# A change to a kernel

A Trainium2 kernel in raw Bass. Each change is traced through the code before it is run; then its result is given, and at the end why.

## The kernel

This version passes the check below. Parts that the changes do not touch are left out, as marked.

~~~python
from contextlib import ExitStack
import concourse.bass as bass
from concourse import mybir
F32 = mybir.dt.float32
BF16 = mybir.dt.bfloat16
F16 = mybir.dt.float16
I32 = mybir.dt.int32
U32 = mybir.dt.uint32
ALU = mybir.AluOpType
ACT = mybir.ActivationFunctionType
AXX = mybir.AxisListType.X
P = 128
MASKED = -1e30
EPS_BN = 1e-5
EPS_POST = 1e-5
EPS_FFN = 1e-6
RSQRT_GUESS = float(0x5F3759DF)
RSQRT_OPS = 14
class Progress:
    def __init__(self, eng, sem):
        self.eng, self.sem, self.base, self.n = eng, sem, 0, 0
    def did(self, ins):
        ins.then_inc(self.sem, 1)
        self.n += 1
    def settle(self):
        self.eng.wait_ge(self.sem, self.base + self.n)
def wait(eng, sem, value):
    if isinstance(value, int) and value <= 0:
        return
    eng.wait_ge(sem, value)
def run_steps(eng, step, total, unroll, front, back, progress=None, per_step=0):
    loops = (total - front - back) // unroll
    for k in range(front):
        step(k, k % unroll, k // unroll, k)
    if loops:
        start = progress.n if progress else 0
        with eng.Fori(0, loops) as i:
            if progress:
                progress.base = eng.snap(i * (unroll * per_step))
            for j in range(front, front + unroll):
                step(eng.snap(i * unroll + j), j % unroll, eng.snap(i + j // unroll), None)
            if progress:
                assert progress.n - start == unroll * per_step, (progress.n - start, unroll * per_step)
        if progress:
            progress.base, progress.n = 0, start + loops * unroll * per_step
    for k in range(front + loops * unroll, total):
        step(k, k % unroll, k // unroll, k)
def build(nc, x, w_attn, w_proj, la_a, la_b, lp_a, lp_b, gamma, beta, r_ls, r_lb, r_w, r_b,
          e_ls, e_lb, w1, b1, w2, b2, out):
    NB, T, C = x.shape
    E, H, _ = w1.shape
    R = la_a.shape[1]
    HC = H // P
    NTOK = NB * T
    NT = NTOK // P
    TPB = T // P
    CAP = NTOK + P
    DUMMY = E * CAP
    NB0 = 22
    NG = 2 * E
    NTILE = 2 * NT + NG
    NTILE0 = 2 * NB0 * TPB + E
    assert NTILE % 4 == 0 and NTILE <= 2 * P and NTILE - NTILE0 >= 2 * NB0
    assert C == P and TPB == 2
    queue = nc.dram_tensor("queue", [DUMMY + NG * P, P], F32, kind="Internal").ap()
    yrows = nc.dram_tensor("yrows", [NTILE * P, P], F32, kind="Internal").ap()
    with ExitStack() as ctx:
        def sb(name, shape, dt=F32):
            return ctx.enter_context(nc.sbuf_tensor(name, shape, dt))
        def sem(name):
            return ctx.enter_context(nc.semaphore(name))
        bank = [ctx.enter_context(nc.psum_tensor(f"bank{i}", [P, 512], F32)) for i in range(8)]
        xT = sb("xT", [P, NTOK])
        x_all = sb("x_all", [P, NT, P])
        w1T = sb("w1T", [P, E, H])
        w2T = sb("w2T", [P, E, HC, P])
        b2_bc = sb("b2_bc", [P, E, P])
        oh_all = sb("oh_all", [P, NT, 2, E])
        pos_all = sb("pos_all", [P, NT, 2], I32)
        gates = sb("gates", [P, NT, 2])
        ypos = sb("ypos", [P, NT, 2], I32)
        late_used = [0]
        def late(shape):
            n, at = 1, late_used[0]
            for d in shape[1:]:
                n *= d
            late_used[0] += n
            assert late_used[0] <= NTOK
            names = "abcd"[:len(shape) - 1]
            return xT[:, at:at + n].rearrange(f"p ({' '.join(names)}) -> p {' '.join(names)}",
                                              **dict(zip(names, shape[1:])))
        ident = sb("ident", [P, P])
        ident_b = sb("ident_b", [P, P], BF16)
        mask_b = sb("mask_b", [P, P], BF16)
        before = sb("before", [P, P], F16)
        not_before = sb("not_before", [P, P], F16)
        ones_h = sb("ones_h", [P, P], F16)
        ones = sb("ones", [P, P])
        ones_b = sb("ones_b", [P, P], BF16)
        zeros = sb("zeros", [P, P])
        inv_c = sb("inv_c", [1, P])
        iota_e = sb("iota_e", [P, E])
        ebase = sb("ebase", [P, E])
        one_col = sb("one_col", [P, 1])
        s_const, s_par, s_go = sem("s_const"), sem("s_par"), sem("s_go")
        s_pe, s_dve, s_act, s_pool = sem("s_pe"), sem("s_dve"), sem("s_act"), sem("s_pool")
        CH, RING = 4, 4
        NCH = NT // CH
        xin = sb("xin", [P, RING, CH, 132])
        s_xin = [sem(f"s_xin{i}") for i in range(RING)]
        s_t1, s_cp1 = sem("s_t1"), sem("s_cp1")
        s_ev = [sem("s_ev_act"), sem("s_ev_dve")]
        x_chunks = x.rearrange("b t c -> (b t) c").rearrange("(n j p) c -> n p j c", j=CH, p=P)
        wa = sb("wa", [P, 3, P])
# ... lines 115 to 134 left out
        MT = sb("MT", [P, P])
# ... lines 136 to 142 left out
        RW = sb("RW", [P, E])
# ... lines 144 to 152 left out
        U = 4
# ... lines 154 to 172 left out
        (s_xts, s_z, s_v, s_zs, s_vs, s_sc, s_mx, s_p, s_pt, s_pts, s_y, s_xh, s_xht, s_xhts,
         s_lg, s_oh, s_rk, s_pos, s_vv, s_ln, s_rr, s_yr, s_lr) = [sem(n) for n in (
            "s_xts", "s_z", "s_v", "s_zs", "s_vs", "s_sc", "s_mx", "s_p", "s_pt", "s_pts", "s_y", "s_xh",
            "s_xht", "s_xhts", "s_lg", "s_oh", "s_rk", "s_pos", "s_vv", "s_ln", "s_rr", "s_yr", "s_lr")]
        s_scat = [sem(f"s_scat{i}") for i in range(U)]
        n0_h = sb("n0_h", [P, E], F16)
        n_all = sb("n_all", [P, E])
# ... lines 180 to 190 left out
        tab_p = sb("tab_p", [P, 2, 2])
        tab = sb("tab", [1, 2, NTILE], I32)
        tab_row, tab_e = tab[:, 0, :], tab[:, 1, :]
        ends_i = sb("ends_i", [1, E], I32)
        ohs = late([P, NT * 2, E])
        yf = sb("yf", [P, NT * 2])
        gd = sb("gd", [P, NT])
        gsum = sb("gsum", [P, NT])
        s_n0, s_tot, s_tabp, s_tabt, s_tab, s_pad, s_padd, s_zero, s_gd, s_ge = [sem(n) for n in (
            "s_n0", "s_tot", "s_tabp", "s_tabt", "s_tab", "s_pad", "s_padd", "s_zero", "s_gd", "s_ge")]
        s_ypos = sem("s_ypos")
        XR = 4
        xg = late([P, XR, P])
        xgT = late([P, 2, P])
        w1c = late([P, XR, H])
        hs = late([P, 2, HC, P])
        ysb = late([P, XR, P])
        s_xg = [sem(f"s_xg{i}") for i in range(XR)]
        s_yo = [sem(f"s_yo{i}") for i in range(XR)]
        s_gt, s_gts, s_w1s, s_h, s_hs, s_yy, s_ys = [sem(n) for n in (
            "s_gt", "s_gts", "s_w1s", "s_h", "s_hs", "s_yy", "s_ys")]
        gy = late([P, U, TPB, 2, P])
        yidx = sb("yidx", [P, U, TPB, 2], I32)
        st7, mv7 = sb("st7", [P, TPB, 6]), sb("mv7", [P, TPB, 2])
        neg_mv = sb("neg_mv", [P, NT, 2])
        eps_col = sb("eps_col", [P, 1])
        ln7, r7 = sb("ln7", [P, 2, TPB]), sb("r7", [P, 2, TPB])
        sh7 = sb("sh7", [P, 2, TPB])
        ln70, r70, sh70 = [sb(n, [P, NB0 * TPB]) for n in ("ln70", "r70", "sh70")]
        s_sh70 = sem("s_sh70")
        s_yi, s_comb, s_mv, s_ln7, s_r7, s_sh7, s_os, s_out = [sem(n) for n in (
            "s_yi", "s_comb", "s_mv", "s_ln7", "s_r7", "s_sh7", "s_os", "s_out")]
        s_gy = [sem(f"s_gy{i}") for i in range(U)]
        N_PARAM = 14
        s_own_dve, s_own_pool = sem("s_own_dve"), sem("s_own_pool")
        def own_wait(eng, s_own):
            eng.sem_inc(s_own, 1)
        out_v = out.rearrange("b (j p) c -> b p j c", p=P)
        s_x1 = sem("s_x1")
        zero_col = sb("zero_col", [P, 1])
        def x_row(b, t):
            return x_all[:, bass.ds(b * TPB + t, 1), :].rearrange("p a c -> p (a c)")
        block = ctx.enter_context(nc.Block())
        @block.sync
        def _(sp):
            def load_chunk(c, slot):
                sp.dma_start(xin[:, slot, :, 0:P], x_chunks[c]).then_inc(s_xin[slot], 16)
            for c in range(RING):
                load_chunk(c, c)
            with nc.allow_non_contiguous_dma(reason="small parameters, transposed"):
                for dst, src in ((wa[:], w_attn.rearrange("(i a) c -> i a c", a=3)), (wp[:], w_proj),
                                 (aA[:], la_a), (aB[:], la_b), (pA[:], lp_a), (pB[:], lp_b),
                                 (gb[:, 0, :], gamma.rearrange("(a p) -> p a", p=P)),
                                 (gb[:, 1, :], beta.rearrange("(a p) -> p a", p=P)),
                                 (rls[:], r_ls.unsqueeze(1)), (rlb[:], r_lb.unsqueeze(1)),
                                 (rb[:], r_b.unsqueeze(0)), (rwT[:], r_w.rearrange("e d -> d e")),
                                 (els[:], e_ls.rearrange("e d -> d e")), (elb[:], e_lb.rearrange("e d -> d e"))):
                    sp.dma_start(dst, src).then_inc(s_par, 16)
            sp.dma_start(b2_bc[:], b2.partition_broadcast(P)).then_inc(s_go, 16)
            with sp.Fori(1, NCH // RING) as i:
                for j in range(RING):
                    sp.wait_ge(s_t1, i * RING + (j - RING + 1))
                    sp.wait_ge(s_cp1, i * RING + (j - RING + 1))
                    load_chunk(i * RING + j, j)
            wait(sp, s_const, 1)
            sp.dma_start(queue[DUMMY:DUMMY + NG * P, :].rearrange("(a p) c -> p a c", p=P),
                         zeros[:, :].unsqueeze(1).to_broadcast([P, NG, P])).then_inc(s_zero, 16)
            def load_expert(e, slot):
                wait(sp, s_w2t, e - 1)
                wait(sp, s_w1f, e - 1)
                sp.dma_start(w1n[:, slot], w1[e].rearrange("(k p) d -> p k d", p=P)).then_inc(s_w[slot], 16)
                sp.dma_start(w2n[:, slot], w2[e]).then_inc(s_w[slot], 16)
                sp.dma_start(b1r[:, slot], b1[e].unsqueeze(0)).then_inc(s_w[slot], 16)
            for e in range(2):
                load_expert(e, e)
# ... lines 266 to 269 left out
            for e in range(E):
                end = sp.value_load(ends_i[0:1, e:e + 1], min_val=e * CAP, max_val=e * CAP + NTOK)
                sp.dma_start(queue[bass.ds(end, P), :], zeros[:]).then_inc(s_padd, 16)
            for q in range(U):
# ... lines 274 to 276 left out
            sp.wait_ge(s_tab, 1)
            def load_rows(j, slot):
                wait(sp, s_gt, j - XR + 1)
                row = sp.value_load(tab_row[0:1, bass.ds(j, 1)], min_val=0, max_val=DUMMY + (NG - 1) * P)
                sp.dma_start(xg[:, slot], queue[bass.ds(row, P), :]).then_inc(s_xg[slot], 16)
            run_steps(sp, lambda k, slot, use, known: load_rows(k, slot), NTILE, XR, XR, 0)
            with sp.Fori(0, NB) as b:
                sp.wait_ge(s_os, b + 1)
                sp.dma_start(out_v[b], x_all[:, bass.ds(b * TPB, TPB), :]).then_inc(s_out, 16)
            sp.wait_ge(s_out, 16 * NB)
        @block.gpsimd
        def _(pool):
            pg = Progress(pool, s_pool)
            pg.did(pool.memset(ones[:], 1.0))
            pg.did(pool.memset(ones_b[:], 1.0))
            pg.did(pool.memset(ones_h[:], 1.0))
            pg.did(pool.memset(cv3[:], 0.0))
            pg.did(pool.iota(base_h[:], [[0, TPB], [CAP // P, E]], base=0, channel_multiplier=0,
                             allow_small_or_imprecise_dtypes=True))
            pg.did(pool.memset(zeros[:], 0.0))
            pg.did(pool.memset(inv_c[:], 1.0 / C))
            pg.did(pool.memset(one_col[:], 1.0))
            pg.did(pool.memset(zero_col[:], 0.0))
            for s in range(RING):
                pg.did(pool.memset(xin[:, s, :, P:P + 1], 1.0))
            pg.did(pool.memset(mask_b[:], 0.0))
            pg.did(pool.iota(iota_e[:], [[1, E]], base=0, channel_multiplier=0, allow_small_or_imprecise_dtypes=True))
            pg.did(pool.iota(g_iota[:], [[1, NG + 1]], base=0, channel_multiplier=0, allow_small_or_imprecise_dtypes=True))
            pg.did(pool.iota(look[:, 1, 0:NG], [[0, 2], [1, E]], base=0, channel_multiplier=0,
                             allow_small_or_imprecise_dtypes=True))
            pg.did(pool.memset(look[:, 1, NG:NG + 1], E - 1.0))
            pg.did(pool.memset(eps_col[:], EPS_POST))
            pg.did(pool.iota(j_iota[:], [[P, 2]], base=0, channel_multiplier=1, allow_small_or_imprecise_dtypes=True))
            pg.did(pool.iota(base_g[:, 0, :], [[CAP, E]], base=0, channel_multiplier=0, allow_small_or_imprecise_dtypes=True))
            pg.did(pool.iota(ebase[:], [[CAP, E]], base=0, channel_multiplier=0, allow_small_or_imprecise_dtypes=True))
            pg.settle()
            pg.did(pool.affine_select(out=ident[:], in_=ones[:], pattern=[[-1, P]], compare_op=ALU.is_equal,
                                      fill=0.0, base=0, channel_multiplier=1))
            pg.did(pool.affine_select(out=ident_b[:], in_=ones_b[:], pattern=[[-1, P]], compare_op=ALU.is_equal,
                                      fill=0.0, base=0, channel_multiplier=1))
            pg.did(pool.affine_select(out=mask_b[:], in_=mask_b[:], pattern=[[-1, P]], compare_op=ALU.is_ge,
                                      fill=MASKED, base=0, channel_multiplier=1))
            pg.did(pool.affine_select(out=before[:], in_=ones_h[:], pattern=[[1, P]], compare_op=ALU.is_gt,
                                      fill=0.0, base=0, channel_multiplier=-1))
            pg.did(pool.affine_select(out=not_before[:], in_=ones_h[:], pattern=[[-1, P]], compare_op=ALU.is_ge,
                                      fill=0.0, base=0, channel_multiplier=1))
            pg.settle()
            pool.sem_inc(s_const, 1)
            with pool.Fori(0, NCH // RING) as i:
                for j in range(RING):
                    pool.wait_ge(s_xin[j], i * 16 + 16)
                    pool.tensor_copy(x_all[:, bass.ds(i * (RING * CH) + j * CH, CH), :],
                                     xin[:, j, :, 0:P]).then_inc(s_cp1, 1)
            def scatter_step(b, q, use, known):
                wait(pool, s_pos, b + 1)
                own_wait(pool, s_own_pool)
                for t in range(TPB):
                    for c in range(2):
                        pool.indirect_dma_start(
                            out=queue, out_offset=bass.IndirectOffsetOnAxis(pos_i[:, q, t, c:c + 1], 0),
                            in_=xh[:, q, t, :], in_offset=None).then_inc(s_scat[q], 16)
            run_steps(pool, scatter_step, NB, U, 0, 0)
            def gather_step(b, r, n_tiles):
                wait(pool, s_comb, b - U + 1)
                pool.tensor_copy(yidx[:, r], ypos[:, bass.ds(b * TPB, TPB), :]).then_inc(s_yi, 1)
                wait(pool, s_yi, b + 1)
                own_wait(pool, s_own_pool)
                for t in range(TPB):
                    for c in range(2):
                        pool.indirect_dma_start(
                            out=gy[:, r, t, c, :], out_offset=None, in_=yrows[0:n_tiles * P, :],
                            in_offset=bass.IndirectOffsetOnAxis(yidx[:, r, t, c:c + 1], 0)).then_inc(s_gy[r], 16)
            for first, last, n_tiles in ((0, NB0, NTILE0), (NB0, NB, NTILE)):
                for q in range(XR):
                    pool.wait_ge(s_yo[q], 16 * len(range(q, n_tiles, XR)))
                if first == 0:
                    pool.wait_ge(s_ypos, 1)
                run_steps(pool, lambda n, q, use, known: gather_step(n + first, (q + first) % U, n_tiles),
                          last - first, U, U if first == 0 else 0, 0)
        s_fold_pe, s_fold_dve = sem("s_fold_pe"), sem("s_fold_dve")
        @block.tensor
        def _(pe):
# ... lines 359 to 361 left out
            def gram_zero(start):
                return mm(gram, zeros[:], xin[:, 0, 0, 0:P + 1], start=start, stop=not start)
            pe.wait_ge(s_xin[0], 16)
            gram_zero(True)
            def chunk_step(k, q, use, known):
                pe.wait_ge(s_xin[q], use * 16 + 16)
                wait(pe, s_ev[q % 2], use * 2 + q // 2)
                for t in range(CH):
                    tr(bank[q % 2][:, t * P:(t + 1) * P], xin[:, q, t, 0:P], ident[:])
                for t in range(CH):
                    last = mm(gram, xin[:, q, t, 0:P], xin[:, q, t, 0:P + 1], start=False, stop=False)
                last.then_inc(s_t1, 1)
            run_steps(pe, chunk_step, NCH, RING, RING, 0)
            gram_zero(False)
            def round_opens(r):
                wait(pe, s_fold_dve, r)
# ... lines 378 to 404 left out
            mm(bank[3][:, 2 * P:2 * P + E], rl_bc[:], rwT[:], start=True, stop=False)
            mm(bank[3][:, 2 * P:2 * P + E], inv_c[:], rb[:], start=False, stop=True).then_inc(s_fold_pe, 1)
            round_opens(5)
            def expert_step(e, q, use, known):
                pe.wait_ge(s_w[q], use * 48 + 48)
                wait(pe, s_w1c, e - 1)
                wait(pe, s_w2c, e - 1)
# ... lines 412 to 420 left out
                mm(bank[4 + q][:], l_bc[:, q, :], w1raw[:, q, :], start=True, stop=False)
                mm(bank[4 + q][:], inv_c[:], b1r[:, q, :], start=False, stop=True).then_inc(s_w1f, 1)
            run_steps(pe, expert_step, E, 2, 2, 0)
            pe.wait_ge(s_w2c, E)
# ... lines 425 to 428 left out
            def add(t, weights, m, **kw):
                return mm(bank[7][:, t * E:(t + 1) * E], weights[:], m, skip_group_check=True, **kw)
            mm(tally, ones_h[:], base_h[:].rearrange("p t e -> p (t e)"), start=True, stop=False,
               skip_group_check=True)
            def rank_rest(s):
                for t in range(TPB):
                    add(t, not_before, m_sum[:, s, t, :], start=False, stop=False)
                return add(0, ones_h, m_sum[:, s, 1, :], start=False, stop=False)
            def z_and_v(b, s, q):
                pe.wait_ge(s_xts, b + 1)
                wait(pe, s_zs, b)
                mm(bank[0][:, 0:T], MT[:], xTs[:, s, :], start=True, stop=True).then_inc(s_z, 1)
                wait(pe, s_vs, b)
                for t in range(TPB):
                    o = bank[1][:, t * P:(t + 1) * P]
                    mm(o, ones_b[:], cv3[:], start=True, stop=False)
                    last = mm(o, xTs[:, s, t * P:(t + 1) * P], wvvT[:], start=False, stop=True)
                last.then_inc(s_v, 1)
            def scores(b, s):
                pe.wait_ge(s_zs, b + 1)
                wait(pe, s_p, b - 1)
                sc = bank[2 + s]
                mm(sc[:, 0:P], ident_b[:], mask_b[:], start=True, stop=False)
                mm(sc[:, 0:P], zT[:, s, 0:P], xTs[:, s, 0:P], start=False, stop=True)
                mm(sc[:, P:2 * P], zT[:, s, P:T], xTs[:, s, 0:P], start=True, stop=True)
                mm(sc[:, 2 * P:3 * P], ident_b[:], mask_b[:], start=True, stop=False)
                mm(sc[:, 2 * P:3 * P], zT[:, s, P:T], xTs[:, s, P:T], start=False, stop=True).then_inc(s_sc, 1)
            def attend_step(k, q, use, known):
                has = {d: known is None or 0 <= known - d < NB for d in (-1, 1, 3, 4)}
                if known == 0:
# ... lines 459 to 478 left out
                if has[1]:
# ... lines 480 to 485 left out
                    mm(bank[5][:, 0:P], prT[:, s, 0, :], v0, start=True, stop=True)
                    mm(bank[5][:, P:T], prT[:, s, 1, :], v0, start=True, stop=False)
                    mm(bank[5][:, P:T], prT[:, s, 2, :], v1, start=False, stop=True).then_inc(s_y, 1)
                if has[3]:
                    b, s = k - 3, (q - 3) % 2
# ... lines 491 to 496 left out
                if has[4]:
                    b, s = k - 4, q % 2
                    pe.wait_ge(s_oh, b + 1)
                    wait(pe, s_pos, b)
                    if known is None or known > 4:
                        rank_rest(1 - s)
                    add(0, before, m_sum[:, s, 0, :], start=False, stop=False)
                    add(1, ones_h, m_sum[:, s, 0, :], start=False, stop=False)
                    add(1, before, m_sum[:, s, 1, :], start=False, stop=False).then_inc(s_rk, 1)
            run_steps(pe, attend_step, NB + 4, U, 5, 4)
            pe.wait_ge(s_n0, 1)
            mm(bank[4][:, 0:E], ones_h[:], n0_h[:], start=True, stop=True)
            pe.wait_ge(s_pos, NB)
            rank_rest((NB - 1) % 2).then_inc(s_tot, 1)
            pe.wait_ge(s_tabp, 1)
            for kind in range(2):
                for h in range(2):
                    last = mm(bank[4][0:1, (kind * 2 + h) * P:(kind * 2 + h + 1) * P], tab_p[:, h, kind:kind + 1],
                              ident[:], start=True, stop=True)
            last.then_inc(s_tabt, 1)
            pe.wait_ge(s_tab, 1)
            def ffn_step(k, q, use, known):
                if known is None or known >= 2:
                    e = pe.value_load(tab_e[0:1, bass.ds(k - 2, 1)], min_val=0, max_val=E - 1)
                if known is None or known < NTILE:
                    pe.wait_ge(s_xg[q], use * 16 + 16)
                    wait(pe, s_gts, k - 1)
                    tr(bank[q % 2][:, 0:P], xg[:, q, :], ident[:]).then_inc(s_gt, 1)
                if known is None or 0 <= known - 1 < NTILE:
                    j, s = k - 1, (q - 1) % 2
                    pe.wait_ge(s_gts, j + 1)
                    pe.wait_ge(s_w1s, j + 1)
                    wait(pe, s_hs, j - 1)
                    for h in range(HC):
                        last = mm(bank[2 + s][:, h * P:(h + 1) * P], w1c[:, (q - 1) % XR, h * P:(h + 1) * P], xgT[:, s, :],
                                  start=True, stop=True)
                    last.then_inc(s_h, 1)
                if known is None or 0 <= known - 2 < NTILE:
                    j, s = k - 2, q % 2
                    pe.wait_ge(s_hs, j + 1)
                    wait(pe, s_ys, j - 1)
                    for h in range(HC):
                        last = mm(bank[4 + s][:, 0:P], hs[:, s, h, :],
                                  w2T[:, bass.ds(e, 1), h, :].rearrange("p a d -> p (a d)"),
                                  start=(h == 0), stop=(h == HC - 1))
                    last.then_inc(s_yy, 1)
            run_steps(pe, ffn_step, NTILE + 2, XR, 4, 2)
        @block.scalar
        def _(act):
            def cp(out_, in_, bias=0.0):
                return act.activation(out_, in_, ACT.Identity, bias=bias)
            act.wait_ge(s_const, 1)
            with act.Fori(0, NCH // 2) as i:
                act.wait_ge(s_t1, i * 2 + 1)
                cp(xT[:, bass.ds(i * (2 * CH * P), CH * P)], bank[0][:]).then_inc(s_ev[0], 1)
            def expert_step(e, q, use, known):
                act.wait_ge(s_w1t, e + 1)
                wait(act, s_w1o, e - 1)
                cp(w1raw[:, q, :], bank[q][:]).then_inc(s_w1c, 1)
                act.wait_ge(s_w2t, e + 1)
                cp(w2T[:, bass.ds(e, 1), :, :].rearrange("p a h d -> p (a h d)"), bank[2 + q][:]).then_inc(s_w2c, 1)
            run_steps(act, expert_step, E, 2, 2, 0)
            act.preload_act_table_set("natural_log_exp_and_others")
            for h in range(2):
                act.wait_ge(s_ev[h], NCH // 2)
            act.wait_ge(s_fold_dve, 5)
            def copy_xT(b, s):
                wait(act, s_sc, b - 1)
                cp(xTs[:, s, :], xT[:, bass.ds(b * T, T)]).then_inc(s_xts, 1)
            def copy_z_v(b, q):
                act.wait_ge(s_z, b + 1)
                wait(act, s_sc, b - 1)
                cp(zT[:, q % 2, :], bank[0][:, 0:T], bias=u_z[:]).then_inc(s_zs, 1)
                act.wait_ge(s_v, b + 1)
                wait(act, s_y, b - U + 1)
                cp(vs[:, q % U].rearrange("p t c -> p (t c)"), bank[1][:, 0:T]).then_inc(s_vs, 1)
            def attend_step(k, q, use, known):
                has = {d: known is None or 0 <= known - d < NB for d in (-2, -1, 0, 1, 2, 3)}
                if known == 0:
                    copy_xT(0, 0)
                    copy_xT(1, 1)
                    copy_z_v(0, 0)
                if has[0]:
# ... lines 580 to 582 left out
                    wait(act, s_yr, b - U + 1)
                    act.activation(pr[:, s, 0, :], bank[2 + s][:, 0:P], ACT.Exp, bias=nmax[:, s, 0:1],
                                   accum_out=rsum[:, q % U, 0:1])
                    act.activation(pr[:, s, 1:3, :].rearrange("p t c -> p (t c)"), bank[2 + s][:, P:3 * P], ACT.Exp,
                                   bias=nmax[:, s, 1:2], accum_out=rsum[:, q % U, 1:2]).then_inc(s_p, 1)
                if has[1]:
                    b, s = k - 1, (q - 1) % 2
                    act.wait_ge(s_pt, b + 1)
                    wait(act, s_y, b - 1)
                    cp(prT[:, s].rearrange("p t c -> p (t c)"), bank[4][:, 0:3 * P]).then_inc(s_pts, 1)
                if has[-1]:
                    copy_z_v(k + 1, q + 1)
                if has[3]:
                    b, s = k - 3, (q - 3) % 2
                    act.wait_ge(s_xht, b + 1)
                    wait(act, s_lg, b - 1)
                    cp(xhT[:, s].rearrange("p t c -> p (t c)"), bank[6][:, 0:T], bias=one_col[:]).then_inc(s_xhts, 1)
                if has[-2]:
                    copy_xT(k + 2, q % 2)
                if has[3]:
                    for t in range(TPB):
                        last = act.activation(x_row(k - 3, t), x_row(k - 3, t), ACT.Identity, bias=zero_col[:],
                                              scale=rr_all[:, bass.ds(k - 3, 1), 0, t])
                    last.then_inc(s_x1, 1)
                if has[2]:
                    b, s = k - 2, q % 2
                    act.wait_ge(s_vv, b + 1)
                    act.activation(lnv[:, s], vv[:, s], ACT.Ln).then_inc(s_ln, 1)
                    act.wait_ge(s_ln, b + 1)
                    act.activation(rr_all[:, bass.ds(b, 1), :, :].rearrange("p a n t -> p (a n) t"), lnv[:, s], ACT.Exp,
                                   scale=-0.5).then_inc(s_rr, 1)
            run_steps(act, attend_step, NB + 3, U, 5, 3)
            act.wait_ge(s_gd, 1)
            act.activation(gates[:, :, 1], gd[:], ACT.Exp).then_inc(s_ge, 1)
            def ffn_step(k, q, use, known):
                if known is None or known < NTILE:
                    act.wait_ge(s_gt, k + 1)
                    wait(act, s_h, k - 1)
                    cp(xgT[:, q % 2, :], bank[q % 2][:, 0:P], bias=one_col[:]).then_inc(s_gts, 1)
                if known is None or 0 <= known - 1 < NTILE:
                    j, s = k - 1, (q - 1) % 2
                    act.wait_ge(s_h, j + 1)
                    wait(act, s_yy, j - 1)
                    act.activation(hs[:, s].rearrange("p h t -> p (h t)"), bank[2 + s][:], ACT.Gelu).then_inc(s_hs, 1)
                if known is None or 0 <= known - 3:
                    j, slot = k - 3, (q - 3) % XR
                    act.wait_ge(s_ys, j + 1)
                    act.dma_start(yrows[bass.ds(j * P, P), :], ysb[:, slot]).then_inc(s_yo[slot], 16)
            run_steps(act, ffn_step, NTILE + 3, XR, XR, 3)
            act.preload_act_table_set("natural_log_exp_and_others")
            def rsqrt_act(out_, ln_, neg_var, done):
                act.activation(ln_, neg_var, ACT.Ln, bias=eps_col[:], scale=-1.0).then_inc(s_ln7, 1)
                act.wait_ge(s_ln7, done + 1)
                act.activation(out_, ln_, ACT.Exp, scale=-0.5).then_inc(s_r7, 1)
            def norm(b, t, scale, shift):
                return act.activation(x_row(b, t), x_row(b, t), ACT.Identity, bias=shift, scale=scale)
            act.wait_ge(s_mv, NB0)
            rsqrt_act(r70[:], ln70[:], neg_mv[:, 0:NB0 * TPB, 1], 0)
            act.wait_ge(s_sh70, 1)
            with act.Fori(0, NB0) as b:
                for t in range(TPB):
                    tile = bass.ds(b * TPB + t, 1)
                    last = norm(b, t, r70[:, tile], sh70[:, tile])
                last.then_inc(s_os, 1)
            def norm_step(n, s, use, known):
                b = n + NB0
                mine = neg_mv[:, bass.ds(b * TPB, TPB), :]
# ... lines 650 to 652 left out
                for t in range(TPB):
                    last = act.activation(sh7[:, s, t:t + 1], mine[:, t, 0:1], ACT.Identity, bias=zero_col[:],
                                          scale=r7[:, s, t:t + 1])
                last.then_inc(s_sh7, 1)
# ... lines 657 to 659 left out
                last.then_inc(s_os, 1)
            run_steps(act, norm_step, NB - NB0, 2, 0, 0)
        @block.vector
        def _(v):
            pg = Progress(v, s_dve)
            def op(ins):
                pg.did(ins)
            def rsqrt(out_, in_, t_i, t_f):
                op(v.tensor_scalar(t_i, in_.bitcast(I32), 1, None, ALU.logical_shift_right))
# ... lines 669 to 751 left out
            v.sem_inc(s_fold_dve, 1)
            def expert_step(e, q, use, known):
                wait(v, s_w1f, e - 1)
                v.tensor_scalar(l_bc[:, q, :], ones[:], el_d[:, bass.ds(e, 1)], None, ALU.mult).then_inc(s_lbc, 1)
                v.wait_ge(s_w1f, e + 1)
                v.scalar_tensor_tensor(out=w1T[:, bass.ds(e, 1), :].rearrange("p a h -> p (a h)"),
                                       in0=w1raw[:, q, :], scalar=els[:, bass.ds(e, 1)], in1=bank[4 + q][:],
                                       op0=ALU.mult, op1=ALU.add).then_inc(s_w1o, 1)
# ... lines 760 to 762 left out
            rkb = bank[7][:, 0:TPB * E].rearrange("p (t e) -> p t e", e=E)
            def attend_step(k, q, use, known):
                has = {d: known is None or 0 <= known - d < NB for d in (0, 1, 2, 3, 4, 5)}
                if known == NB + 1:
# ... lines 767 to 772 left out
                def one_hots(b):
                    return oh_all[:, bass.ds(b * TPB, TPB), :, :]
# ... lines 775 to 781 left out
                if has[3]:
                    b, slot = k - 3, (q - 3) % U
                    v.wait_ge(s_rr, b + 1)
                    wait(v, s_scat[slot], (use if q == 3 else use - 1) * (16 * 2 * TPB))
                    for t in range(TPB):
                        last = v.tensor_scalar(xh[:, slot, t, :], x_row(b, t), mv[:, (q - 3) % 2, t, 0:1],
# ... lines 788 to 791 left out
                if has[2]:
                    v.wait_ge(s_y, b2 + 1)
                    for t in range(TPB):
                        last = v.scalar_tensor_tensor(
# ... lines 796 to 809 left out
                if has[4]:
                    for t in range(TPB):
                        op(v.max_index(ix8[:, t, :], mx8[:, t, :], lgb[:, t, :]))
                    v.tensor_tensor(gd[:, bass.ds(b4 * TPB, TPB)], mx8[:, :, 1], mx8[:, :, 0],
                                    ALU.subtract).then_inc(s_lr, 1)
                if has[2]:
                    if not has[4]:
                        v.wait_ge(s_yr, b2 + 1)
                    for t in range(TPB):
                        op(v.bn_stats(st6[:, t, :], x_row(b2, t)))
# ... lines 820 to 837 left out
            PER_STEP = 1 + 2 + 1 + 2 + 2 + 1 + 1 + 2 + 1
# ... lines 839 to 858 left out
            pg.settle()
            op(v.tensor_tensor(tb0[:], incl[:], tiles[:], ALU.subtract))
            op(v.tensor_scalar(look[:, 0, NG:NG + 1], incl[:, NG - 1:NG], -float(P), float(DUMMY), ALU.mult, ALU.add))
            op(v.tensor_tensor(cmp[:], j_iota[:].unsqueeze(2).to_broadcast([P, 2, NG]),
# ... lines 863 to 878 left out
            pg.settle()
            v.sem_inc(s_tabp, 1)
            v.wait_ge(s_tabt, 1)
            op(v.tensor_copy(tab[:], bank[4][0:1, :].rearrange("p (n j) -> p n j", n=2)[:, :, 0:NTILE]))
            pg.settle()
            v.sem_inc(s_tab, 1)
            def late_routing(part):
                if part == 0:
                    n0_rows = NB0 * TPB * 2
                    for g, rows in enumerate((slice(0, n0_rows), slice(n0_rows, NT * 2))):
                        n = rows.stop - rows.start
                        op(v.tensor_tensor(ohs[:, rows, :], oh_all[:].rearrange("p t k e -> p (t k) e")[:, rows, :],
                                           look[:, 0, g * E:(g + 1) * E].unsqueeze(1).to_broadcast([P, n, E]),
                                           ALU.mult))
                    v.wait_ge(s_ge, 1)
                    op(v.tensor_scalar(gsum[:], gates[:, :, 1], 1.0, None, ALU.add))
                elif part == 1:
                    op(v.tensor_reduce(yf[:], ohs[:], AXX, ALU.add))
                    op(v.reciprocal(gates[:, :, 0], gsum[:]))
                else:
                    op(v.tensor_tensor(ypos[:].rearrange("p t k -> p (t k)"),
                                       pos_all[:].rearrange("p t k -> p (t k)"), yf[:], ALU.subtract))
                    op(v.tensor_tensor(gates[:, :, 1], gates[:, :, 1], gates[:, :, 0], ALU.mult))
                pg.settle()
            v.wait_ge(s_go, 16)
            def ffn_part(k, q, used, fetch, finish):
                if fetch:
                    fetch_w1(k + AHEAD, q + AHEAD)
                if finish:
                    j, s, slot = k - 2, q % 2, (q - 2) % XR
                    e = v.value_load(tab_e[0:1, bass.ds(j, 1)], min_val=0, max_val=E - 1)
                    v.wait_ge(s_yy, j + 1)
                    wait(v, s_yo[slot], used * 16)
                    v.tensor_tensor(ysb[:, slot, :], bank[4 + s][:, 0:P],
                                    b2_bc[:, bass.ds(e, 1), :].rearrange("p a c -> p (a c)"), ALU.add
                                    ).then_inc(s_ys, 1)
            AHEAD = 2
            def fetch_w1(k, q):
                e = v.value_load(tab_e[0:1, bass.ds(k, 1)], min_val=0, max_val=E - 1)
                wait(v, s_h, k - XR + 1)
                v.tensor_copy(w1c[:, q % XR, :], w1T[:, bass.ds(e, 1), :].rearrange("p a h -> p (a h)")
                              ).then_inc(s_w1s, 1)
            for k in range(AHEAD):
                fetch_w1(k, k)
            def ffn_step(k, q, use, known):
                ffn_part(k, q, use if q >= 2 else use - 1, True, known is None or known >= 2)
                if known in (1, 2, 3):
                    late_routing(known - 1)
                if known == 3:
                    v.sem_inc(s_ypos, 1)
            K0 = NTILE + 2 - 2 * NB0
            run_steps(v, ffn_step, K0, XR, 4 + K0 % XR, 0)
            def combine_half(b, r, use, half, stats=True, moments=True):
                pg.settle()
                if half == 0:
                    if stats:
                        v.sem_inc(s_comb, 1)
                    wait(v, s_gy[r], use * 64 + 64)
                for t in range(TPB):
                    op(v.scalar_tensor_tensor(
                        out=x_row(b, t), in0=gy[:, r, t, half, :], scalar=gates[:, bass.ds(b * TPB + t, 1), half],
                        in1=x_row(b, t), op0=ALU.mult, op1=ALU.add))
                if half == 0 and moments:
                    store_moments(b - 2)
                if stats:
                    moments_half(b - 1, half)
            def moments_half(b, half):
                for t in range(TPB):
                    if half == 0:
                        op(v.bn_stats(st7[:, t, :], x_row(b, t)))
                    else:
                        op(v.bn_aggr(mv7[:, t, :], st7[:, t, :]))
            def store_moments(b):
                v.tensor_scalar(neg_mv[:, bass.ds(b * TPB, TPB), :], mv7[:], -1.0, None, ALU.mult).then_inc(s_mv, 1)
            v.wait_ge(s_x1, NB)
            def both_step(m, q, use, known):
                k, kq = m + K0, (q + K0) % XR
                ffn_part(k, kq, (K0 - 2) // XR + use * (2 * U // XR) + (q + (K0 - 2) % XR) // XR,
                         known is None or known + K0 + AHEAD < NTILE, True)
                combine_half(use * U + q // 2, q // 2, use, q % 2, known is None or known >= 2,
                             known is None or known >= 4)
            BOTH = 2 * NB0
            run_steps(v, both_step, BOTH, 2 * U, 4 + (BOTH - 4 - 4) % (2 * U), 4, progress=pg, per_step=4)
            def tail_step(n, q, use, known):
                b, r = n + NB0, (q + NB0) % U
                b_use = use + NB0 // U + (q + NB0 % U) // U
                for half in range(2):
                    combine_half(b, r, b_use, half)
                if known == 1:
                    v.wait_ge(s_r7, 1)
                    v.tensor_tensor(sh70[:], neg_mv[:, 0:NB0 * TPB, 0], r70[:], ALU.mult).then_inc(s_sh70, 1)
            NB1 = NB - NB0
            TAIL_FRONT = U + NB1 % U
            run_steps(v, tail_step, NB1, U, TAIL_FRONT, 0, progress=pg, per_step=8)
            pg.settle()
            store_moments(NB - 2)
# ... lines 975 to 979 left out
NAMES = ("x", "W_attn", "W_proj", "lora_attn_A", "lora_attn_B", "lora_proj_A", "lora_proj_B", "bn_gamma", "bn_beta")
FFN_NAMES = ("router_ln_scale", "router_ln_bias", "router_w", "router_b", "expert_ln_scale", "expert_ln_bias",
             "w1", "b1", "w2", "b2")
def kernel(**inputs):
    import numpy as np
    import concourse.bacc as bacc
    from concourse.bass_utils import run_bass_kernel_spmd
    nc = bacc.Bacc("TRN2", target_bir_lowering=False, num_devices=1)
    arrays, args = {}, []
    for name in ["L0_attn_" + n for n in NAMES] + ["L0_ffn_" + n for n in FFN_NAMES]:
        a = np.ascontiguousarray(inputs[name])
        arrays[name] = a
        args.append(nc.dram_tensor(name, a.shape, mybir.dt.from_np(a.dtype), kind="ExternalInput").ap())
    shape = inputs["L0_attn_x"].shape
    out = nc.dram_tensor("out", shape, F32, kind="ExternalOutput").ap()
# ... lines 995 to 998 left out
~~~

## The check

Each version is built for the chip and then run in the instruction-level simulator with its race detector on. The run must end, and the outputs must be finite and agree with the reference within bounds. A version can fail by a data race, a semaphore race, a deadlock, NaN or inf, wrong values, a read of memory that it has not written, or a refusal by the build. The simulator fills memory that was never written with NaN and refuses most reads of bytes that still belong to an earlier tile. The race detector takes semaphore waits and drains, with what follows from them, as order. Queue order serves between TensorE's matmuls and transposes, except in the row-tile case below; on another engine it does not order a compute instruction's write after an earlier compute instruction's read, whatever the distance. It also counts as data races, when nothing orders them, two engines on one PSUM bank and 32-partition quadrant, reads included; two matmuls from different row tiles of one tiling mode into one bank and quadrant; and two Pool instructions in which different Q7 cores both read or both write the same 16 partitions, the cores being counted from each operand's start partition. A wait on an engine's compute instruction covers its earlier compute instructions. Most reads of SBUF or PSUM bytes last written under another tensor's name are refused, padding included.

## Change 1, to the kernel above

~~~diff
--- before.py
+++ after.py
@@ -74,7 +74,9 @@
         x_all = sb("x_all", [P, NT, P])
         w1T = sb("w1T", [P, E, H])
         w2T = sb("w2T", [P, E, HC, P])
-        b2_bc = sb("b2_bc", [P, E, P])
+        b2_bc = sb("b2_bc", [P, E * P])
+        b2p = sb("b2p", [P, 3, E * P], BF16)
+        b2_3 = sb("b2_3", [P, E, P], BF16)
         oh_all = sb("oh_all", [P, NT, 2, E])
         pos_all = sb("pos_all", [P, NT, 2], I32)
         gates = sb("gates", [P, NT, 2])
@@ -226,7 +228,7 @@
         def own_wait(eng, s_own):
             eng.sem_inc(s_own, 1)
         out_v = out.rearrange("b (j p) c -> b p j c", p=P)
-        s_x1 = sem("s_x1")
+        s_x1, s_b2 = sem("s_x1"), sem("s_b2")
         zero_col = sb("zero_col", [P, 1])
         def x_row(b, t):
             return x_all[:, bass.ds(b * TPB + t, 1), :].rearrange("p a c -> p (a c)")
@@ -246,7 +248,7 @@
                                  (rb[:], r_b.unsqueeze(0)), (rwT[:], r_w.rearrange("e d -> d e")),
                                  (els[:], e_ls.rearrange("e d -> d e")), (elb[:], e_lb.rearrange("e d -> d e"))):
                     sp.dma_start(dst, src).then_inc(s_par, 16)
-            sp.dma_start(b2_bc[:], b2.partition_broadcast(P)).then_inc(s_go, 16)
+            sp.dma_start(b2_bc[:], b2.rearrange("e d -> (e d)").partition_broadcast(P)).then_inc(s_go, 16)
             with sp.Fori(1, NCH // RING) as i:
                 for j in range(RING):
                     sp.wait_ge(s_t1, i * RING + (j - RING + 1))
@@ -291,6 +293,7 @@
             pg.did(pool.memset(ones_b[:], 1.0))
             pg.did(pool.memset(ones_h[:], 1.0))
             pg.did(pool.memset(cv3[:], 0.0))
+            pg.did(pool.memset(b2_3[:], 0.0))
             pg.did(pool.iota(base_h[:], [[0, TPB], [CAP // P, E]], base=0, channel_multiplier=0,
                              allow_small_or_imprecise_dtypes=True))
             pg.did(pool.memset(zeros[:], 0.0))
@@ -327,6 +330,16 @@
                     pool.wait_ge(s_xin[j], i * 16 + 16)
                     pool.tensor_copy(x_all[:, bass.ds(i * (RING * CH) + j * CH, CH), :],
                                      xin[:, j, :, 0:P]).then_inc(s_cp1, 1)
+            pool.wait_ge(s_go, 16)
+            for n in range(3):
+                pg.did(pool.tensor_copy(b2p[:, n, :], b2_bc[:]))
+                pg.settle()
+                row = slice(32 * n, 32 * n + 1)
+                pg.did(pool.tensor_copy(b2_3[row].rearrange("p e d -> p (e d)"), b2p[row, n, :]))
+                if n < 2:
+                    pg.did(pool.tensor_tensor(b2_bc[:], b2_bc[:], b2p[:, n, :], ALU.subtract))
+                pg.settle()
+            pool.sem_inc(s_b2, 1)
             def scatter_step(b, q, use, known):
                 wait(pool, s_pos, b + 1)
                 own_wait(pool, s_own_pool)
@@ -514,6 +527,7 @@
                     last = mm(bank[4][0:1, (kind * 2 + h) * P:(kind * 2 + h + 1) * P], tab_p[:, h, kind:kind + 1],
                               ident[:], start=True, stop=True)
             last.then_inc(s_tabt, 1)
+            pe.wait_ge(s_b2, 1)
             pe.wait_ge(s_tab, 1)
             def ffn_step(k, q, use, known):
                 if known is None or known >= 2:
@@ -535,10 +549,12 @@
                     j, s = k - 2, q % 2
                     pe.wait_ge(s_hs, j + 1)
                     wait(pe, s_ys, j - 1)
+                    mm(bank[4 + s][:, 0:P], ones_b[:], b2_3[:, bass.ds(e, 1), :].rearrange("p a d -> p (a d)"),
+                       start=True, stop=False)
                     for h in range(HC):
                         last = mm(bank[4 + s][:, 0:P], hs[:, s, h, :],
                                   w2T[:, bass.ds(e, 1), h, :].rearrange("p a d -> p (a d)"),
-                                  start=(h == 0), stop=(h == HC - 1))
+                                  start=False, stop=(h == HC - 1))
                     last.then_inc(s_yy, 1)
             run_steps(pe, ffn_step, NTILE + 2, XR, 4, 2)
         @block.scalar
@@ -619,16 +635,21 @@
                     act.wait_ge(s_gt, k + 1)
                     wait(act, s_h, k - 1)
                     cp(xgT[:, q % 2, :], bank[q % 2][:, 0:P], bias=one_col[:]).then_inc(s_gts, 1)
+                if known is None or known >= 3:
+                    j, slot = k - 3, (q - 3) % XR
+                    act.wait_ge(s_yy, j + 1)
+                    wait(act, s_yo[slot], (use if q == 3 else use - 1) * 16)
+                    cp(ysb[:, slot, :], bank[4 + (q - 3) % 2][:, 0:P], bias=zero_col[:]).then_inc(s_ys, 1)
                 if known is None or 0 <= known - 1 < NTILE:
                     j, s = k - 1, (q - 1) % 2
                     act.wait_ge(s_h, j + 1)
                     wait(act, s_yy, j - 1)
                     act.activation(hs[:, s].rearrange("p h t -> p (h t)"), bank[2 + s][:], ACT.Gelu).then_inc(s_hs, 1)
-                if known is None or 0 <= known - 3:
+                if known is None or known >= 3:
                     j, slot = k - 3, (q - 3) % XR
                     act.wait_ge(s_ys, j + 1)
                     act.dma_start(yrows[bass.ds(j * P, P), :], ysb[:, slot]).then_inc(s_yo[slot], 16)
-            run_steps(act, ffn_step, NTILE + 3, XR, XR, 3)
+            run_steps(act, ffn_step, NTILE + 3, XR, 8, 3)
             act.preload_act_table_set("natural_log_exp_and_others")
             def rsqrt_act(out_, ln_, neg_var, done):
                 act.activation(ln_, neg_var, ACT.Ln, bias=eps_col[:], scale=-1.0).then_inc(s_ln7, 1)
@@ -900,18 +921,6 @@
                                        pos_all[:].rearrange("p t k -> p (t k)"), yf[:], ALU.subtract))
                     op(v.tensor_tensor(gates[:, :, 1], gates[:, :, 1], gates[:, :, 0], ALU.mult))
                 pg.settle()
-            v.wait_ge(s_go, 16)
-            def ffn_part(k, q, used, fetch, finish):
-                if fetch:
-                    fetch_w1(k + AHEAD, q + AHEAD)
-                if finish:
-                    j, s, slot = k - 2, q % 2, (q - 2) % XR
-                    e = v.value_load(tab_e[0:1, bass.ds(j, 1)], min_val=0, max_val=E - 1)
-                    v.wait_ge(s_yy, j + 1)
-                    wait(v, s_yo[slot], used * 16)
-                    v.tensor_tensor(ysb[:, slot, :], bank[4 + s][:, 0:P],
-                                    b2_bc[:, bass.ds(e, 1), :].rearrange("p a c -> p (a c)"), ALU.add
-                                    ).then_inc(s_ys, 1)
             AHEAD = 2
             def fetch_w1(k, q):
                 e = v.value_load(tab_e[0:1, bass.ds(k, 1)], min_val=0, max_val=E - 1)
@@ -921,7 +930,7 @@
             for k in range(AHEAD):
                 fetch_w1(k, k)
             def ffn_step(k, q, use, known):
-                ffn_part(k, q, use if q >= 2 else use - 1, True, known is None or known >= 2)
+                fetch_w1(k + AHEAD, q + AHEAD)
                 if known in (1, 2, 3):
                     late_routing(known - 1)
                 if known == 3:
@@ -952,9 +961,8 @@
                 v.tensor_scalar(neg_mv[:, bass.ds(b * TPB, TPB), :], mv7[:], -1.0, None, ALU.mult).then_inc(s_mv, 1)
             v.wait_ge(s_x1, NB)
             def both_step(m, q, use, known):
-                k, kq = m + K0, (q + K0) % XR
-                ffn_part(k, kq, (K0 - 2) // XR + use * (2 * U // XR) + (q + (K0 - 2) % XR) // XR,
-                         known is None or known + K0 + AHEAD < NTILE, True)
+                if known is None or known + K0 + AHEAD < NTILE:
+                    fetch_w1(m + K0 + AHEAD, q + K0 + AHEAD)
                 combine_half(use * U + q // 2, q // 2, use, q % 2, known is None or known >= 2,
                              known is None or known >= 4)
             BOTH = 2 * NB0
~~~

### Trace

1. Hunks in order.
- `b2_bc` becomes [P, E*P]; new bf16 tensors `b2p` [P,3,E*P] and `b2_3` [P,E,P].
- New semaphore `s_b2`.
- The `b2` DMA source is flattened; it still increments `s_go` by 16.
- Pool: `memset(b2_3, 0)` among the constants.
- Pool: waits `s_go`, splits `b2_bc` into three bf16 parts into rows 0, 32, 64 of `b2_3`, increments `s_b2`.
- PE: waits `s_b2`.
- PE `ffn_step`: a bias matmul `ones_b` × `b2_3[e]` opens the group in `bank[4+s]`; the `w2T` matmuls all take `start=False`.
- ACT `ffn_step`: new copy `bank[4+(q-3)%2]` → `ysb`, waits `s_yy`, `s_yo`, increments `s_ys`; front 3 wide of XR becomes 8.
- DVE: `ffn_part` and `v.wait_ge(s_go, 16)` removed; `fetch_w1` is called directly in `ffn_step` and `both_step`.

2. Pool split, ordering. The memset of `b2_3` precedes two `pg.settle()` calls, so all rows are written before the row copies. Trip n=0: copy `b2_bc`→`b2p[:,0]`, settle; copy `b2p[0:1,0]`→`b2_3[0:1]`; subtract `b2_bc -= b2p[:,0]`; settle. The write of `b2_bc` follows its read by the first copy across a settle. `pg` of Pool is not handed to any `run_steps`, so `base` stays 0 and the `Fori` copies count on `s_cp1`; the settle targets are right.

3. Pool split, Q7 cores. Between the two settles stand two unordered Pool instructions: the row copy and `tensor_tensor(b2_bc, b2_bc, b2p[:, n, :])`. Both read `b2p[row, n, :]`. The check counts two Pool instructions in which different cores both read the same 16 partitions, cores counted from each operand's start partition.
- n=0: row copy starts at partition 0, core 0 reads partition 0; the subtract's core 0 reads partitions 0-15. Same core.
- n=1: `row = slice(32, 33)`; the operand starts at 32, so core 0 reads partition 32. The subtract starts at 0, so partitions 32-47 belong to core 2. Core 0 and core 2 both read `b2p` at partition 32, the same bytes, with no wait between `pg.did(tensor_copy)` and `pg.did(tensor_tensor)`. The Trainium skill, "GPSIMD Engine Reference", states that consecutive Pool instructions form no barrier between cores. This matches the detector's rule, on every schedule.
- n=2: no subtract; the copy at partition 64 sits between two settles.

4. Values of the split. Three bf16 parts carry about 24 bits; `ones_b.T @ b2_3[:, e]` sums rows 0, 32, 64 plus zero rows in fp32 and yields b2 on all 128 output partitions. Both operands are bf16 in SBUF. No Pool operand lies in PSUM. A bf16 matmul followed by fp32 ones in one group appears in the same form at `mm(o, ones_b[:], cv3[:], start=True...)`; the group's `start=True` moves to the bias matmul, which writes all of `[:, 0:P]`, so the later ones accumulate. `pe.wait_ge(s_b2, 1)` follows the final settle and covers the read.

5. `s_go`. DVE's wait is gone together with its only printed read of `b2_bc`; Pool now waits for 16 before the first read. SP issues that DMA before any wait, so the Pool wait cannot block for ever.

6. ACT copy, `s_yo` count. With slot=(q-3)%4, earlier stores on the slot number j//4. k=3: q=3, use=0, j=0, wait 0 skipped. k=4: q=0, use=1, j=1, (1-1)*16=0. k=7: q=3, use=1, j=4, wait 16, the store of j=0. k=8: q=0, use=2, j=5, wait 16 on slot 1, the store of j=1. Last, k=NTILE+2: q=2, j=NTILE-1, use=NTILE/4, wait (NTILE/4-1)*16, which equals j//4 × 16. With front 8 the loop's smallest value is 16. Each store on a slot is issued only after the previous one on it has been waited on, so one DMA is in flight per semaphore. The bank index `(q-3)%2` equals j%2, PE's `s`.

7. Loop shape. total NTILE+3, front 8, back 3: loops=(NTILE-8)//4, exact as NTILE%4==0; the tail is k=NTILE..NTILE+2, all `known`. Inside the loop k<NTILE holds, so the `xgT` copy is in range.

8. Bank 4/5 handoff. PE writes tile j after `wait(pe, s_ys, j-1)`, i.e. ACT's copy of j-2 from the same bank has completed. ACT reads after `s_yy >= j+1`. The store waits `s_ys >= j+1` on ACT itself, closing the same-engine read after write. For j=0, DVE's read of `bank[4]` for `tab` is closed by `pe.wait_ge(s_tab, 1)`.

9. Deadlock test. ACT step k needs `s_gt>=k+1` (PE step k), `s_h>=k-1`, `s_yy>=k-2` (PE step k-1), `s_h>=k` (PE step k). PE step k needs `s_gts>=k` (ACT step k-1), `s_hs>=k-1` (ACT step k-1), `s_ys>=k-3` (tile k-4, ACT step k-1). No cycle. DVE in `both_step` waits on `s_gy`, which needs stores of tiles below NTILE0. By then DVE has fetched `w1c` up to K0+2-1 = NTILE+3-44 and beyond; the assert gives NTILE-44 >= NTILE0. The store of tile NTILE0-1 occurs at ACT step NTILE0+2, after the Gelu of tile NTILE0+1, needing `w1s` of that tile, ≤ NTILE-43. Fetched through NTILE-41. The wait can be met.

10. Waits lost with `ffn_part`. DVE no longer waits on `s_yy` or `s_yo`. `ysb` aliases `xT` through `late`; the writer moves to ACT, whose earlier `xT` reads are ordered through `s_gt`, which follows `s_tab` and `s_xts`. DVE's `w1c` write keeps `wait(v, s_h, k-XR+1)`; `gy` reads keep `s_gy`. `ohs` and `ysb` are disjoint ranges. After the FFN, ACT's norm phase waits on `s_mv`, unchanged. `zero_col` is written before `s_const`, which ACT awaits.

11. Space. Growth is 3·E·128·2 + E·128·2 = 1024·E bytes per partition; E, NTOK and the left-out tensors are not given, so the total cannot be formed. A refusal for space remains possible but unsupported by printed lines. Parts of `attend_step`, `expert_step` and `norm_step` are left out and are not touched by the diff.

12. Weighing. The FFN handoffs, counts and accumulation flags close. The fault in step 3 stands: at n=1 the one-row copy from partition 32 and the full subtract read `b2p` partition 32 from different Q7 cores with no settle between them. It is certain on every schedule and comes early, just after the input phase, ahead of any FFN work. Only a space refusal at build could precede it. The forecast is a data race between two Pool instructions.

Verdict before the run: it fails with a data race (chance of passing: 14 in 100).

### Result

The version failed with a data race.

~~~text
RaceCondition: Serialization hazard (Pool instruction with Q7 core 0 reading SBUF partitions 32-47 then Pool instruction with Q7 core 2 reading SBUF partitions 32-47): the earlier instruction is Pool instruction #54 and engine Pool is only synchronized with Pool instructions through #53 when the current instruction issues; two Q7 cores both reading, or both writing, the same 16 SBUF partitions at the same time can corrupt data and hang the Pool engine (seen on trn2 hardware). Make the Pool engine wait for the earlier instruction's completion before it issues the current one.
Earlier instruction:
I-558 :  PL TensorCopy wait:S[s_pool]>=32 out=[dt.bfloat16@b2_3_set+32768:[[1024, 1], [1, 1024]]] in=[dt.bfloat16@b2p_set+99328:[[3072, 1], [1, 1024]]]  update:S[s_pool]++1
Current instruction:
I-559 :  PL TensorTensor out=[dt.float32@b2_bc_set:[[1024, 128], [1, 1024]]] in=[dt.float32@b2_bc_set:[[1024, 128], [1, 1024]], dt.bfloat16@b2p_set+1024:[[3072, 128], [1, 1024]]] op=AluOpType.subtract  update:S[s_pool]++1
~~~

## Trying a fix

Step 3 found this fault. I-558, Pool instruction #54, is its row copy at n=1: 99328 = 32 * 3072 + 1024. I-559 is the subtract, whose core 2 reads partitions 32-47. Pool is synchronized only through #53. A settle between the two has to supply the missing wait.

~~~diff
--- before.py
+++ after.py
@@ -337,4 +337,5 @@
                 row = slice(32 * n, 32 * n + 1)
                 pg.did(pool.tensor_copy(b2_3[row].rearrange("p e d -> p (e d)"), b2p[row, n, :]))
+                pg.settle()
                 if n < 2:
                     pg.did(pool.tensor_tensor(b2_bc[:], b2_bc[:], b2p[:, n, :], ALU.subtract))
~~~

The subtract now issues only after s_pool counts the row copy, so cores 0 and 2 no longer read b2p together. The other neighbours of each row copy already stand behind a settle. Counts in `pg` stay right and no space is added. The build got as far as the simulator, so a space refusal is unlikely. What remains is a fault in the FFN handoffs, or a tolerance, that this early race hid; the trace's steps 6 to 9 make that the smaller part. Chance of passing: 85 in 100.

The patched version passed the check.

The run confirms that the added `pg.settle()` closes the race and that no second fault lay behind it in the simulator; the patched version was not run on a chip. The patch cures the fault and gives up the overlap of row copy and subtract. At `n = 0`, where both start at partition 0, the wait is not needed; at `n = 2` it repeats the next settle. No other printed place needs mending.

## Why change 1 failed

The rule that decides is the check's: cores are counted from each operand's start partition, and different cores may not both read the same 16 partitions without a wait. The message repeats the second half, and its core numbers, 0 and 2 on partitions 32-47, fit the first. Reading the same bytes unchanged is no excuse. Nothing protected these lines before, since both instructions are new in this change; the kernel's printed Pool compute operands all start at partition 0. The message reports corruption and hangs seen on trn2.

The trace in hindsight. Step 3 decided it. Step 1 is false in "front 3 wide of XR becomes 8": the front was `XR` = 4, and 3 is the back. The counts of steps 6, 7 and 9 recount correctly. Step 4's fp32 parallel at `cv3` rested on left-out dtypes. Step 11's space doubt is settled: the build passed, and rows of 1024 elements give E = 8, a growth of 8192 bytes per partition. The patched version, differing by one settle, bears out the FFN handoffs in the simulator.

To carry over. When two Pool compute instructions touch the same 16 partitions with no completion wait between them, count the Q7 core in each from its own operand's start partition. Where the cores differ and both read or both write these partitions, the later instruction needs a wait for the earlier one or an explicit drain between them, even if both only read. Where one core serves both, as at `n = 0`, this rule asks for no wait.
